# Reordering the SP queue's batch-0 output stores, batch-1 row loads and context pieces at the batch boundary

A Trainium2 kernel in raw Bass, reviewed for correctness before it was run.

## The reference

~~~python
import numpy as np
import jax
import jax.numpy as jnp
def _softmax(x, axis=-1):
    return jax.nn.softmax(x, axis=axis)
def _gelu(x):
    return jax.nn.gelu(x, approximate=True)
def _silu(x):
    return jax.nn.silu(x)
def _sigmoid(x):
    return jax.nn.sigmoid(x)
def _layernorm(x, axis=-1, eps=1e-05):
    m = jnp.mean(x, axis=axis, keepdims=True)
    v = jnp.var(x, axis=axis, keepdims=True)
    return (x - m) / jnp.sqrt(v + eps)
def _scatter_add(tgt, idx, src, axis=0):
    return tgt.at[idx].add(src)
def _segment_sum(src, seg, n):
    return jax.ops.segment_sum(src, seg, n)
kernel_name = 'mk_flamingo_gated_d1_seqx_r2_639a69'
def setup_inputs(seed: int=0):
    np.random.seed(seed)
    _w = jnp.asarray
    def _rec_inputs():
        import jax
        import jax.numpy as jnp
        _rk = jax.random.key(seed)
        x = -0.000125 + 0.9999 * jax.random.normal(jax.random.fold_in(_rk, 1), (2, 1024, 2048), jnp.float32)
        _lenS = 1024 - jax.random.randint(jax.random.fold_in(_rk, 7), (2,), 0, max(1, 1024 // 4) + 1, jnp.int32)
        _lenS2 = 2048 - jax.random.randint(jax.random.fold_in(_rk, 8), (2,), 0, max(1, 2048 // 4) + 1, jnp.int32)
        _ctx_4096P = jax.random.normal(jax.random.fold_in(_rk, 11), (2, 16, 2048), jnp.float32)
        _ctx_4096c = jax.random.dirichlet(jax.random.fold_in(_rk, 511), 0.3 * jnp.ones((16,), jnp.float32), (2, 2048))
        _ctx_4096t = jnp.einsum('bsk,bkd->bsd', _ctx_4096c, _ctx_4096P)
        _ctx_4096t = _ctx_4096t * jax.lax.rsqrt(jnp.mean(jnp.square(_ctx_4096t)) + 1e-12) * 0.953939
        ctx_4096 = -5.72187e-05 + 0.999849 * (_ctx_4096t + 0.3 * jax.random.normal(jax.random.fold_in(_rk, 611), (2, 2048, 2048), jnp.float32))
        _g = jax.random.normal(jax.random.fold_in(_rk, 9001), (2, 1), jnp.float32)
        _g = jnp.sign(_g) * jnp.maximum(jnp.abs(_g), 1.0) + (_g == 0) * 1.0
        g_xattn = _g[0]
        g_ffn = _g[1]
        return (x, ctx_4096, g_xattn, g_ffn)
    x, ctx_4096, g_xattn, g_ffn = _rec_inputs()
    def _L0_xattn_setup():
        import jax, jax.numpy as jnp
        import numpy as np
        QMIN = 0.0
        QMAX = 255.0
        def fake_quant(x, scale, zp):
            s = scale.reshape(())
            z = zp.reshape(())
            q = jnp.clip(jnp.round(x / s + z), QMIN, QMAX)
            return (q - z) * s
        key = jax.random.key(seed)
        k1, k2 = jax.random.split(key)
        B, M, K, N = (4, 1024, 2048, 2048)
        x1 = jax.random.normal(k1, (B, M, K), dtype=jnp.float32)
        x2 = jax.random.normal(k2, (B, K, N), dtype=jnp.float32)
        x1_scale = jnp.full((1,), 8.0 / 255.0, dtype=jnp.float32)
        x1_zp = jnp.full((1,), 128.0, dtype=jnp.float32)
        x2_scale = jnp.full((1,), 8.0 / 255.0, dtype=jnp.float32)
        x2_zp = jnp.full((1,), 128.0, dtype=jnp.float32)
        return {'x1': x1, 'x2': x2, 'x1_scale': x1_scale, 'x1_zp': x1_zp, 'x2_scale': x2_scale, 'x2_zp': x2_zp}
    _L0_xattn_all = _L0_xattn_setup()
    _L0_xattn_in = {k: v for k, v in _L0_xattn_all.items() if k in ('x1_scale', 'x1_zp', 'x2_scale', 'x2_zp')}
    del _L0_xattn_all
    def _L0_ffn_setup():
        import jax, jax.numpy as jnp
        import numpy as np
        EPS = 1e-05
        QN, QP = (-128.0, 127.0)
        key = jax.random.key(seed)
        kx, kw = jax.random.split(key)
        x = jax.random.normal(kx, (4, 1024, 2048), dtype=jnp.float32)
        weight = jax.random.normal(kw, (2048, 2048), dtype=jnp.float32)
        return {'x': x, 'weight': weight}
    _L0_ffn_all = _L0_ffn_setup()
    _L0_ffn_in = {k: v for k, v in _L0_ffn_all.items() if k in ('weight',)}
    del _L0_ffn_all
    return {'x': x, 'ctx_4096': ctx_4096, 'g_xattn': g_xattn, 'g_ffn': g_ffn, 'L0_xattn_x1_scale': _L0_xattn_in['x1_scale'], 'L0_xattn_x1_zp': _L0_xattn_in['x1_zp'], 'L0_xattn_x2_scale': _L0_xattn_in['x2_scale'], 'L0_xattn_x2_zp': _L0_xattn_in['x2_zp'], 'L0_ffn_weight': _L0_ffn_in['weight']}
def reference(x, ctx_4096, g_xattn, g_ffn, L0_xattn_x1_scale, L0_xattn_x1_zp, L0_xattn_x2_scale, L0_xattn_x2_zp, L0_ffn_weight):
    import jax
    import jax.numpy as jnp
    def _L0_xattn_ref(x1, x2, x1_scale, x1_zp, x2_scale, x2_zp):
        import jax, jax.numpy as jnp
        import numpy as np
        QMIN = 0.0
        QMAX = 255.0
        def fake_quant(x, scale, zp):
            s = scale.reshape(())
            z = zp.reshape(())
            q = jnp.clip(jnp.round(x / s + z), QMIN, QMAX)
            return (q - z) * s
        q1 = fake_quant(x1, x1_scale, x1_zp)
        q2 = fake_quant(x2, x2_scale, x2_zp)
        return jnp.matmul(q1, q2)
    def _L0_ffn_ref(x, weight):
        import jax, jax.numpy as jnp
        import numpy as np
        EPS = 1e-05
        QN, QP = (-128.0, 127.0)
        s = QP / jnp.clip(jnp.max(jnp.abs(x), axis=-1, keepdims=True), 1e-05, None)
        q = jnp.clip(jnp.round(x * s), QN, QP)
        xq = q / s
        scale_w = 1.0 / jnp.clip(jnp.mean(jnp.abs(weight)), EPS, None)
        tw = jnp.clip(jnp.round(weight * scale_w), -1.0, 1.0)
        out = jnp.einsum('bsi,oi->bso', xq, tw) / scale_w
        return out
    x = x + jnp.tanh(g_xattn[0]) * _L0_xattn_ref(_layernorm(x, axis=-1), ctx_4096, L0_xattn_x1_scale, L0_xattn_x1_zp, L0_xattn_x2_scale, L0_xattn_x2_zp)
    x = x + jnp.tanh(g_ffn[0]) * _L0_ffn_ref(_layernorm(x, axis=-1), L0_ffn_weight)
    return x
_drawn_inputs = setup_inputs
def setup_inputs(seed=0):
    import zlib
    import numpy as np
    out = dict(_drawn_inputs(seed))
    spreads = {}
    factors = {}
    for name, (base, spread) in spreads.items():
        noise = np.random.default_rng([zlib.crc32(name.encode()), seed]).standard_normal(out[name].shape)
        drawn = base * np.exp(spread * noise) if base else spread * noise
        out[name] = jnp.asarray(drawn.astype(out[name].dtype))
    for name, factor in factors.items():
        out[name] = (out[name] * factor).astype(out[name].dtype)
    return out
~~~

## The kernel before

This version passed the check below.

~~~python
import concourse.bass as bass
from concourse import mybir
from contextlib import ExitStack
def flamingo_gated_block(nc, x, ctx, g_xattn, g_ffn, s1, z1, s2, z2, weight, out):
    f32, bf16 = mybir.dt.float32, mybir.dt.bfloat16
    i8, i16, i32 = mybir.dt.int8, mybir.dt.int16, mybir.dt.int32
    ALU, ACT, AX = mybir.AluOpType, mybir.ActivationFunctionType, mybir.AxisListType
    P = 128
    B, S, D = x.shape
    M = S // P
    K = D // P
    NC = 512
    C = D // NC
    U = C * M
    KP = 2
    PIECES = K // KP
    PW = KP * NC
    NB = 4
    WT = D // P
    TP = 3
    HELD = WT // 2
    TPC = NC // P
    EPS, FLOOR, QP = 1e-5, 1e-5, 127.0
    assert K == WT and M == 2 * NB and K * P == D and ctx.shape == (B, D, D)
    def unit(b, ffn, c, m):
        return (2 * b + ffn) * U + (c // 2) * 2 * M + (m // NB) * 2 * NB + (c % 2) * NB + m % NB
    UPPER = C * PIECES
    AGAIN = UPPER + 2 * HELD
    LATER = AGAIN + 2 * HELD
    def ctx_item(piece):
        return piece if piece < UPPER else LATER + piece - UPPER
    def turn_ln1(b, m):
        return m if b == 0 else 4 * M + m
    def turn_ln2(b, m):
        if b == 1:
            return 5 * M + m
        return M + m if m < 2 else M + TPC + m if m < NB else 2 * M + m
    def turn_w(t):
        return M + 2 + t if t < TPC else M + NB + t if t < HELD else 2 * M + t
    def times(n):
        return sum(1 for i in range(n % TP, n + 1, TP) if not turn_w(HELD) <= i <= turn_w(WT - 1))
    def turned(n):
        return 16 * (n // 2 + 1)
    def again_item(t, half):
        return AGAIN + 2 * (t - HELD) + half
    LN1_OPS, LN2_OPS, PEAK_OPS = 8, 6, 6
    x_t = x.rearrange("b (m p) d -> (b m) p d", p=P)
    out_t = out.rearrange("b (m p) d -> (b m) p d", p=P)
    ctx_t = ctx.rearrange("b (g p i) n -> b g p i n", p=P, i=KP)
    w_t = weight.rearrange("(t p) i -> t p i", p=P)
    es = ExitStack()
    with es:
        def sb(name, shape, dt):
            return es.enter_context(nc.sbuf_tensor(name, shape, dt))
        def sem(name):
            return es.enter_context(nc.semaphore(name))
        h = sb("h", [P, M, D], f32)
        lhs = sb("lhs", [P, M, K, P], bf16)
        q2 = sb("q2", [P, 2, K, NC], bf16)
        tw = sb("tw", [P, C, K, NC], bf16)
        w_held = tw[:, :, :, :].rearrange("p c k n -> p (c k n)").bitcast(f32)
        ring = sb("ring", [P, NB, PW], f32)
        ctx_i8 = sb("ctx_i8", [P, NB, PW], i8)
        tile_i8 = sb("tile_i8", [P, TP, D], i8)
        turned_i8 = sb("turned_i8", [P, 2, D // 2], i16)
        smalls = sb("smalls", [P, 360], f32)
        taken = [0]
        def small(*shape):
            n = shape[0] * (shape[1] if len(shape) > 1 else 1)
            taken[0] += n
            ap = smalls[:, taken[0] - n:taken[0]]
            return ap.rearrange("p (a n) -> p a n", n=shape[1]) if len(shape) > 1 else ap
        raw = small(6)
        th = small(2)
        dz = small(2)
        inv_s = small(2)
        two_inv = small(1)
        gain1 = small(1)
        gate2 = small(1)
        minus_dz = small(2)
        rest = small(2, 2)
        parts = small(3).bitcast(bf16).rearrange("p (i z) -> p i z", z=2)
        odd = small(2)
        odd_sum = small(1)
        odd_zero = small(1).bitcast(i32)
        stats = small(M, 6 * C)
        a1, b1 = small(M), small(M)
        a2, b2 = small(M), small(M)
        half_amax = small(M)
        gain2 = small(M)
        mv, ve, sd, rs, tsd = ([small(2 if i == 0 else 1) for _ in range(2)] for i in range(5))
        hr1 = small(1)
        hr2, nb2 = small(M), small(M)
        amax = small(2)
        inv_amax = small(1)
        w_part = small(2 * HELD + HELD)
        w_sum = small(1)
        w_all = small(1)
        w_mean = small(1)
        w_scale = small(1)
        gate_w = small(1)
        acc = [es.enter_context(nc.psum_tensor(f"acc{i}", [P, NC], f32)) for i in range(NB)]
        spare = es.enter_context(nc.psum_tensor("spare", [P, D], f32))
        gates_in = sem("gates_in")
        quant_in = sem("quant_in")
        x0_in = [sem(f"x0_in{c}") for c in range(C)]
        x_in = [sem(f"x_in{j}") for j in range(NB)]
        ring_in = [sem(f"ring_in{j}") for j in range(NB)]
        held_in = [sem(f"held_in{t}") for t in range(HELD)]
        ring_used = [sem(f"ring_used{j}") for j in range(NB)]
        consts = sem("consts")
        zero_parts = sem("zero_parts")
        tanh_done = sem("tanh_done")
        ctx_ready = sem("ctx_ready")
        ln1 = sem("ln1")
        ln2 = sem("ln2")
        row_done = sem("row_done")
        sqrt1 = sem("sqrt1")
        sqrt2 = sem("sqrt2")
        peak = sem("peak")
        half_ln = sem("half_ln")
        i8_ready = [sem(f"i8_ready{j}") for j in range(TP)]
        turn_done = [sem(f"turn_done{j}") for j in range(2)]
        lhs_x = sem("lhs_x")
        lhs_h = sem("lhs_h")
        tw_ready = sem("tw_ready")
        held_abs = sem("held_abs")
        w_steps = sem("w_steps")
        w_all_done = sem("w_all_done")
        acc_done = sem("acc_done")
        acc_free = sem("acc_free")
        gain2_done = sem("gain2_done")
        stored = [sem(f"stored{j}") for j in range(NB)]
        block = es.enter_context(nc.Block())
        def flat(ap):
            return ap.rearrange("p a n -> p (a n)")
        def converted(n):
            for b in range(B):
                for m in range(M):
                    if n == turn_ln1(b, m):
                        return lhs_x, b * M + m + 1
                    if n == turn_ln2(b, m):
                        return lhs_h, b * M + m + 1
            return tw_ready, next(t for t in range(WT) if n == turn_w(t)) + 1
        def pairs_apart(n):
            return turned_i8[:, n % 2, :].bitcast(i8).rearrange("p (g q i) -> p g i q", q=P, i=2)
        def landed(eng, i):
            eng.wait_ge(ring_in[i % NB], 16 * (i // NB + 1))
        def overwritten(eng, t):
            if t % TPC == 0:
                for n in (turn_w(t // 2), turn_w(t // 2 + 1)):
                    eng.wait_ge(i8_ready[n % TP], times(n))
        def turn(eng, n):
            if n in (turn_ln2(0, 0), turn_ln1(1, 0), turn_ln2(1, 0)):
                eng.wait_ge(turn_done[(n - 1) % 2], turned(n - 1))
            if turn_w(HELD) <= n <= turn_w(WT - 1):
                for half in range(2):
                    i = again_item(HELD + n - turn_w(HELD), half)
                    eng.wait_ge(ring_used[i % NB], i // NB + 1)
            else:
                eng.wait_ge(i8_ready[n % TP], times(n))
            if n >= 2:
                eng.wait_ge(*converted(n - 2))
            eng.dma_start_transpose(turned_i8[:, n % 2, :].rearrange("p (g q) -> p g q", q=P),
                                    tile_i8[:, n % TP, :].bitcast(i16)).then_inc(turn_done[n % 2], 16)
        @block.sync
        def _(sp):
            loads = []
            def pace(landing, value, size):
                behind = 0
                for earlier, reached, its_size in reversed(loads):
                    if behind >= 2:
                        sp.wait_ge(earlier, reached)
                        break
                    behind += its_size
                loads.append((landing, value, size))
            def load_x(b, m):
                pace(x_in[m % NB], 32 * (2 * b + m // NB + (m % NB > 0)), 2)
                if m > NB:
                    sp.wait_ge(x_in[m % NB], 32 * (2 * b + 1))
                for cols in (slice(0, PW), slice(PW, D)):
                    sp.dma_start(h[:, m, cols], x_t[b * M + m][:, cols]).then_inc(x_in[m % NB], 16)
            def load_item(i, src):
                pace(ring_in[i % NB], 16 * (i // NB + 1), 1)
                if i >= NB:
                    sp.wait_ge(ring_used[i % NB], i // NB)
                place = ring[:, i % NB, :]
                sp.dma_start(place if len(src.shape) == 2 else place.rearrange("p (k n) -> p k n", k=KP),
                             src).then_inc(ring_in[i % NB], 16)
            def load_ctx(piece):
                b, c, p = piece // (C * PIECES), piece // PIECES % C, piece % PIECES
                load_item(ctx_item(piece), ctx_t[b, p, :, :, c * NC:(c + 1) * NC])
            def load_upper(first, n):
                load_item(first + n, w_t[HELD + n // 2][:, n % 2 * PW:(n % 2 + 1) * PW])
            def load_held(t):
                pace(held_in[t], 32, 2)
                for s in range(0, D, PW):
                    sp.dma_start(w_held[:, t * D + s:t * D + s + PW], w_t[t][:, s:s + PW]).then_inc(held_in[t], 16)
            def store(b, pair, m):
                cols = slice(pair * 2 * NC, (pair + 1) * 2 * NC)
                sp.wait_ge(acc_free, NB + 1 + unit(b, 1, 2 * pair + 1, m))
                sp.dma_start(out_t[b * M + m][:, cols], h[:, m, cols]).then_inc(stored[m % NB], 16)
            for c in range(C):
                sp.dma_start(h[:, 0, c * NC:(c + 1) * NC], x_t[0][:, c * NC:(c + 1) * NC]).then_inc(x0_in[c], 16)
            for n, v in enumerate((g_xattn, g_ffn)):
                sp.dma_start(raw[:, n:n + 1], v.rearrange("(a n) -> a n", a=1).to_broadcast([P, 1])).then_inc(gates_in, 16)
            def load_pieces(first, end):
                for piece in range(first, end):
                    load_ctx(piece)
            load_pieces(0, 2)
            load_x(0, 1)
            load_pieces(2, 5)
            load_x(0, 2)
            load_pieces(5, 8)
            load_x(0, 3)
            load_pieces(8, 12)
            load_x(0, 4)
            load_pieces(12, 16)
            for m in range(NB + 1, M):
                load_x(0, m)
            load_pieces(16, 20)
            for t in range(HELD):
                load_held(t)
            load_pieces(20, 32)
            for n in range(2 * HELD - 1):
                load_upper(UPPER, n)
            turn(sp, turn_ln2(0, 0))
            load_upper(UPPER, 2 * HELD - 1)
            turn(sp, turn_ln2(0, 1))
            for n in range(NB):
                load_upper(AGAIN, n)
            for t in range(TPC):
                turn(sp, turn_w(t))
            for m in range(2, NB):
                turn(sp, turn_ln2(0, m))
            for t in range(TPC, HELD):
                turn(sp, turn_w(t))
            for m in range(NB, M):
                turn(sp, turn_ln2(0, m))
            for t in range(HELD, WT):
                if t + 2 < WT:
                    for half in range(2):
                        load_upper(AGAIN, 2 * (t + 2 - HELD) + half)
                turn(sp, turn_w(t))
                if t % 2:
                    store(0, 0, t // 2 - NB)
            load_pieces(UPPER, UPPER + PIECES)
            for half in range(2):
                for j in range(NB + 1):
                    m = half * NB + j
                    if j < NB:
                        store(0, 1, m)
                    if j:
                        sp.wait_ge(stored[j - 1], 16 * 2 * (1 + half))
                        load_x(1, m - 1)
                if half == 0:
                    load_pieces(UPPER + PIECES, UPPER + 2 * PIECES)
                    for m in range(NB, M):
                        store(0, 0, m)
            load_pieces(UPPER + 2 * PIECES, UPPER + 4 * PIECES)
            for m in range(M):
                turn(sp, turn_ln2(1, m))
            with sp.Fori(0, 2) as pair:
                with sp.Fori(0, 2) as half:
                    for j in range(NB):
                        sp.wait_ge(acc_free, pair * (2 * M) + half * (2 * NB) + (NB + 1 + unit(1, 1, 1, j)))
                        cols = bass.ds(pair * (2 * NC), 2 * NC)
                        sp.dma_start(out_t[bass.ds(half * NB + (M + j), 1), :, cols].rearrange("o p d -> p (o d)"),
                                     flat(h[:, bass.ds(half * NB + j, 1), cols])).then_inc(stored[j], 16)
            for j in range(NB):
                sp.wait_ge(stored[j], 16 * B * 4)
        @block.gpsimd
        def _(pool):
            def quant(n, tile, scale, offset):
                if n >= TP:
                    pool.wait_ge(turn_done[(n - TP) % 2], turned(n - TP))
                nc.gpsimd.tensor_scalar(tile_i8[:, n % TP, :], tile, scale, offset,
                                        ALU.mult, ALU.add).then_inc(i8_ready[n % TP], 1)
            def quant1(b, m):
                pool.wait_ge(ln1, (b * M + m + 1) * LN1_OPS)
                quant(turn_ln1(b, m), h[:, m, :], a1[:, m:m + 1], b1[:, m:m + 1])
            def quant2(b, m):
                pool.wait_ge(peak, (b * M + m + 1) * PEAK_OPS)
                quant(turn_ln2(b, m), h[:, m, :], a2[:, m:m + 1], b2[:, m:m + 1])
            def ctx_quant(piece):
                i = ctx_item(piece)
                landed(pool, i)
                if piece >= NB:
                    pool.wait_ge(ctx_ready, piece - (NB - 1))
                nc.gpsimd.tensor_scalar(ctx_i8[:, piece % NB, :], ring[:, i % NB, :], inv_s[:, 1:2], dz[:, 1:2],
                                        ALU.mult, ALU.add).then_inc(ring_used[i % NB], 1)
            def held_quant(t):
                quant(turn_w(t), w_held[:, t * D:(t + 1) * D], w_scale[:, 0:1], 0.0)
            def again_quant(t):
                n = turn_w(t)
                pool.wait_ge(turn_done[(n - TP) % 2], turned(n - TP))
                for half in range(2):
                    i = again_item(t, half)
                    landed(pool, i)
                    nc.gpsimd.tensor_scalar(tile_i8[:, n % TP, half * PW:(half + 1) * PW], ring[:, i % NB, :],
                                            w_scale[:, 0:1], 0.0, ALU.mult, ALU.add).then_inc(ring_used[i % NB], 1)
            def step(count, ins):
                count[0] += 1
                ins.then_inc(zero_parts, 1)
                pool.wait_ge(zero_parts, count[0])
            pool.wait_ge(consts, 2)
            G, n = nc.gpsimd, [0]
            step(n, G.tensor_scalar(minus_dz[:, :], dz[:, :], -1.0, 0.0, ALU.mult, ALU.add))
            step(n, G.tensor_copy(parts[:, 0, :], minus_dz[:, :]))
            step(n, G.tensor_tensor(rest[:, 0, :], minus_dz[:, :], parts[:, 0, :], ALU.subtract))
            step(n, G.tensor_copy(parts[:, 1, :], rest[:, 0, :]))
            step(n, G.tensor_tensor(rest[:, 1, :], rest[:, 0, :], parts[:, 1, :], ALU.subtract))
            step(n, G.tensor_copy(parts[:, 2, :], rest[:, 1, :]))
            step(n, G.tensor_tensor(odd[:, :], dz[:, :], dz[:, :], ALU.mult))
            step(n, G.tensor_tensor(odd_sum[:, :], odd[:, 0:1], odd[:, 1:2], ALU.add))
            step(n, G.tensor_scalar(odd_zero[:, :], odd_sum[:, :], 0.0, None, ALU.is_gt))
            for m, pieces in enumerate(((1,), (3,), (5, 7), (8, 9))):
                for piece in pieces:
                    ctx_quant(piece)
                quant1(0, m)
            for piece in range(PIECES + 2, 2 * PIECES):
                ctx_quant(piece)
            for m in range(NB, M):
                quant1(0, m)
            for piece in range(2 * PIECES, 4 * PIECES):
                ctx_quant(piece)
            for m in range(2):
                quant2(0, m)
            pool.wait_ge(w_steps, 1)
            nc.gpsimd.partition_all_reduce(w_all[:, :], w_sum[:, :], P, bass.bass_isa.ReduceOp.add).then_inc(w_all_done, 1)
            pool.wait_ge(w_steps, 3)
            for t in range(1, TPC, 2):
                held_quant(t)
            for m in range(2, NB):
                quant2(0, m)
            for t in range(TPC + 1, HELD, 2):
                held_quant(t)
            for m in range(NB, M):
                quant2(0, m)
            for t in range(HELD + 1, WT, 2):
                again_quant(t)
            for half in range(2):
                for piece in range((4 + half) * PIECES, (5 + half) * PIECES):
                    ctx_quant(piece)
                for m in range(half * NB, (half + 1) * NB):
                    quant1(1, m)
            for piece in range(6 * PIECES, 8 * PIECES):
                ctx_quant(piece)
            for m in range(M):
                quant2(1, m)
        @block.scalar
        def _(act):
            for n, v in enumerate((z1, z2, s1, s2)):
                act.dma_start(raw[:, 2 + n:3 + n], v.rearrange("(a n) -> a n", a=1).to_broadcast([P, 1])).then_inc(quant_in, 16)
            act.wait_ge(gates_in, 2 * 16)
            nc.scalar.activation(th[:, :], raw[:, 0:2], ACT.Tanh).then_inc(tanh_done, 1)
            def ctx_quant(piece):
                i = ctx_item(piece)
                landed(act, i)
                if piece >= NB:
                    act.wait_ge(ctx_ready, piece - (NB - 1))
                nc.scalar.activation(ctx_i8[:, piece % NB, :], ring[:, i % NB, :], ACT.Identity,
                                     bias=dz[:, 1:2], scale=inv_s[:, 1:2]).then_inc(ring_used[i % NB], 1)
            def ctx_bf(piece):
                i, chunk, p = ctx_item(piece), piece // PIECES, piece % PIECES
                act.wait_ge(ring_used[i % NB], i // NB + 1)
                if chunk >= 2:
                    act.wait_ge(acc_done, unit((chunk - 2) // C, 0, (chunk - 2) % C, M - 1) + 1)
                nc.scalar.activation(flat(q2[:, chunk % 2, p * KP:(p + 1) * KP, :]), ctx_i8[:, piece % NB, :],
                                     ACT.Copy).then_inc(ctx_ready, 1)
            def ctx_chunk(chunk):
                for p in range(PIECES):
                    ctx_bf(chunk * PIECES + p)
            def deviation1(b, m):
                act.wait_ge(ln1, (b * M + m) * LN1_OPS + 3)
                nc.scalar.activation(sd[0][:, :], ve[0][:, :], ACT.Sqrt).then_inc(sqrt1, 1)
            def deviation2(b, m):
                act.wait_ge(ln2, (b * M + m) * LN2_OPS + 2)
                nc.scalar.activation(sd[1][:, :], ve[1][:, :], ACT.Sqrt).then_inc(sqrt2, 1)
            def halve(b, m):
                t = b * M + m
                act.wait_ge(ln2, (t + 1) * LN2_OPS)
                if t == 0:
                    act.wait_ge(held_abs, HELD)
                for s in range(2):
                    if t:
                        act.wait_ge(peak, (t - 1) * PEAK_OPS + s + 1)
                    cols = slice(s * PW, (s + 1) * PW)
                    nc.scalar.activation(spare[:, cols], h[:, m, cols], ACT.Identity,
                                         bias=nb2[:, m:m + 1], scale=hr2[:, m:m + 1]).then_inc(half_ln, 1)
            def ln_h_bf(b, m):
                n = turn_ln2(b, m)
                act.wait_ge(turn_done[n % 2], turned(n))
                act.wait_ge(acc_done, unit(b, 0, C - 1, m) + 1)
                nc.scalar.activation(lhs[:, m, :, :].rearrange("p (g i) q -> p g i q", i=2), pairs_apart(n),
                                     ACT.Copy).then_inc(lhs_h, 1)
            def upper_sum(*halves):
                for n in halves:
                    i = UPPER + n
                    landed(act, i)
                    place = ring[:, i % NB, :]
                    nc.scalar.activation(place, place, ACT.Abs, accum_out=w_part[:, n:n + 1]).then_inc(ring_used[i % NB], 1)
            def held_sum(t):
                act.wait_ge(held_in[t], 32)
                if t:
                    act.wait_ge(held_abs, t)
                nc.scalar.activation(spare[:, :], w_held[:, t * D:(t + 1) * D], ACT.Abs,
                                     accum_out=w_part[:, 2 * HELD + t:2 * HELD + t + 1]).then_inc(held_abs, 1)
            def held_quant(t):
                n = turn_w(t)
                act.wait_ge(turn_done[(n - TP) % 2], turned(n - TP))
                act.wait_ge(w_steps, 3)
                nc.scalar.activation(tile_i8[:, n % TP, :], w_held[:, t * D:(t + 1) * D], ACT.Identity,
                                     scale=w_scale[:, 0:1]).then_inc(i8_ready[n % TP], 1)
            def again_quant(t):
                n = turn_w(t)
                act.wait_ge(turn_done[(n - TP) % 2], turned(n - TP))
                for half in range(2):
                    i = again_item(t, half)
                    landed(act, i)
                    nc.scalar.activation(tile_i8[:, n % TP, half * PW:(half + 1) * PW], ring[:, i % NB, :], ACT.Identity,
                                         scale=w_scale[:, 0:1]).then_inc(ring_used[i % NB], 1)
            def weight_bf(t):
                c = t // TPC
                overwritten(act, t)
                n = turn_w(t)
                act.wait_ge(turn_done[n % 2], turned(n))
                nc.scalar.activation(tw[:, c, :, t % TPC * P:(t % TPC + 1) * P].rearrange("p (g i) q -> p g i q", i=2),
                                     pairs_apart(n), ACT.Sign).then_inc(tw_ready, 1)
            act.wait_ge(consts, 2)
            ctx_quant(0)
            deviation1(0, 0)
            ctx_bf(0)
            ctx_bf(1)
            ctx_quant(2)
            turn(act, turn_ln1(0, 0))
            ctx_bf(2)
            deviation1(0, 1)
            ctx_bf(3)
            ctx_quant(4)
            ctx_bf(4)
            turn(act, turn_ln1(0, 1))
            ctx_quant(6)
            deviation1(0, 2)
            ctx_bf(5)
            ctx_bf(6)
            ctx_bf(7)
            turn(act, turn_ln1(0, 2))
            ctx_bf(8)
            deviation1(0, 3)
            ctx_bf(9)
            ctx_bf(10)
            turn(act, turn_ln1(0, 3))
            ctx_bf(11)
            deviation1(0, 4)
            for piece in range(12, 16):
                ctx_bf(piece)
            turn(act, turn_ln1(0, NB))
            deviation1(0, NB + 1)
            for m in range(NB + 2, M):
                deviation1(0, m)
                turn(act, turn_ln1(0, m - 1))
            turn(act, turn_ln1(0, M - 1))
            for t in range(HELD - 2):
                held_sum(t)
            ctx_chunk(2)
            for t in range(HELD - 2, HELD):
                held_sum(t)
            ctx_chunk(3)
            upper_sum(*range(6))
            for m in range(NB):
                deviation2(0, m)
                upper_sum(6 + 3 * m)
                halve(0, m)
                upper_sum(*range(7 + 3 * m, min(9 + 3 * m, 2 * HELD)))
            for m in range(2):
                ln_h_bf(0, m)
                held_quant(2 * m)
            for t in range(TPC):
                weight_bf(t)
            held_quant(TPC)
            ln_h_bf(0, 2)
            for m in range(NB, M):
                deviation2(0, m)
                if m == NB:
                    ln_h_bf(0, 3)
                    held_quant(TPC + 2)
                halve(0, m)
            ln_h_bf(0, NB)
            again_quant(HELD)
            for m in range(NB + 1, M):
                ln_h_bf(0, m)
            for t in range(HELD, WT, 2):
                if t + 2 < WT:
                    again_quant(t + 2)
                weight_bf(t)
                weight_bf(t + 1)
            for half in range(2):
                ctx_chunk(4 + half)
                for j in range(NB):
                    m = half * NB + j
                    deviation1(1, m)
                    turn(act, turn_ln1(1, m))
            ctx_chunk(6)
            ctx_chunk(7)
            for m in range(M):
                deviation2(1, m)
                halve(1, m)
                if m >= 2:
                    ln_h_bf(1, m - 2)
            for m in range(M - 2, M):
                ln_h_bf(1, m)
        @block.tensor
        def _(pe):
            pe.wait_ge(zero_parts, 9)
            other_zero = pe.value_load(odd_zero[0:1, 0:1], min_val=0, max_val=1)
            def zero_point_terms(bank, m, cc):
                with pe.Fori(0, K) as k:
                    mk = lhs[:, bass.ds(m, 1), bass.ds(k, 1), :].rearrange("p a b n -> p (a b n)")
                    ck = q2[:, bass.ds(cc, 1), bass.ds(k, 1), :].rearrange("p a b n -> p (a b n)")
                    ones = [[parts[:, i, z:z + 1] for i in range(3)] for z in range(2)]
                    for i in range(3):
                        nc.tensor.matmul(bank, ones[0][i].to_broadcast([P, P]), ck, start=False, stop=False)
                        nc.tensor.matmul(bank, mk, ones[1][i].to_broadcast([P, NC]), start=False, stop=False)
                        for o in range(3):
                            nc.tensor.matmul(bank, ones[0][i].to_broadcast([P, P]), ones[1][o].to_broadcast([P, NC]),
                                             start=False, stop=False)
            for b in range(B):
                with pe.Fori(0, 2) as pair, pe.Fori(0, 2) as half, pe.Fori(0, 2) as cc:
                    for j in range(NB):
                        m = half * NB + j
                        pe.wait_ge(lhs_x, half * NB + (b * M + j + 1))
                        pe.wait_ge(acc_free, pair * (2 * M) + half * (2 * NB) + cc * NB + (unit(b, 0, 0, j) + 1))
                        for k in range(K):
                            if j == 0 and k % KP == 0:
                                pe.wait_ge(ctx_ready, pair * (2 * PIECES) + cc * PIECES + (b * C * PIECES + k // KP + 1))
                            if k == K - 1:
                                with pe.If(other_zero != 0):
                                    zero_point_terms(acc[j][:, :], m, cc)
                            done = nc.tensor.matmul(acc[j][:, :], flat(lhs[:, bass.ds(m, 1), k, :]), flat(q2[:, bass.ds(cc, 1), k, :]),
                                                    start=(k == 0), stop=(k == K - 1))
                        done.then_inc(acc_done, 1)
                with pe.Fori(0, 2) as pair, pe.Fori(0, 2) as half, pe.Fori(0, 2) as cc:
                    for j in range(NB):
                        m = half * NB + j
                        if b == 0 and j == 0:
                            pe.wait_ge(tw_ready, pair * (2 * TPC) + cc * TPC + TPC)
                        pe.wait_ge(lhs_h, half * NB + (b * M + j + 1))
                        pe.wait_ge(acc_free, pair * (2 * M) + half * (2 * NB) + cc * NB + (unit(b, 1, 0, j) + 1))
                        for k in range(K):
                            done = nc.tensor.matmul(acc[j][:, :], flat(lhs[:, bass.ds(m, 1), k, :]),
                                                    flat(tw[:, bass.ds(pair * 2 + cc, 1), k, :]),
                                                    start=(k == 0), stop=(k == K - 1))
                        done.then_inc(acc_done, 1)
        @block.vector
        def _(dve):
            V = nc.vector
            def step(count, s, ins):
                count[0] += 1
                ins.then_inc(s, 1)
                dve.wait_ge(s, count[0])
            V.memset(gate_w[:, :], 0.0).then_inc(acc_free, NB)
            dve.wait_ge(quant_in, 4 * 16)
            n_const = [0]
            step(n_const, consts, V.tensor_scalar(dz[:, :], raw[:, 2:4], -128.0, None, ALU.add))
            step(n_const, consts, V.reciprocal(inv_s[:, :], raw[:, 4:6]))
            step(n_const, consts, V.tensor_scalar(two_inv[:, :], inv_s[:, 0:1], 2.0, None, ALU.mult))
            def gains():
                dve.wait_ge(tanh_done, 1)
                n = n_const
                step(n, consts, V.tensor_scalar(gain1[:, :], th[:, 0:1], raw[:, 4:5], raw[:, 5:6], ALU.mult, ALU.mult))
                step(n, consts, V.tensor_scalar(gate2[:, :], th[:, 1:2], 2.0 / QP, None, ALU.mult))
            def half_rstd(n, s, i, out, done, count):
                dve.wait_ge(done, count)
                step(n, s, V.reciprocal(rs[i][:, :], sd[i][:, :]))
                step(n, s, V.scalar_tensor_tensor(out=tsd[i][:, :], in0=rs[i][:, :], scalar=ve[i][:, 0:1],
                                                  in1=sd[i][:, :], op0=ALU.mult, op1=ALU.add))
                step(n, s, V.reciprocal(out, tsd[i][:, :]))
            def ln_x_var(b, m):
                if b or m:
                    dve.wait_ge(x_in[m % NB], 32 * (2 * b + m // NB + (1 if m % NB else 0)))
                n = [(b * M + m) * LN1_OPS]
                for c in range(C):
                    if b == m == 0:
                        dve.wait_ge(x0_in[c], 16)
                    last = V.bn_stats(stats[:, m, 6 * c:6 * c + 6], h[:, m, c * NC:(c + 1) * NC])
                step(n, ln1, last)
                step(n, ln1, V.bn_aggr(mv[0][:, :], stats[:, m, :]))
                step(n, ln1, V.tensor_scalar(ve[0][:, :], mv[0][:, 1:2], EPS, None, ALU.add))
            def ln_x_scale(b, m):
                n = [(b * M + m) * LN1_OPS + 3]
                half_rstd(n, ln1, 0, hr1[:, :], sqrt1, b * M + m + 1)
                step(n, ln1, V.tensor_scalar(a1[:, m:m + 1], hr1[:, :], two_inv[:, 0:1], None, ALU.mult))
                step(n, ln1, V.scalar_tensor_tensor(out=b1[:, m:m + 1], in0=mv[0][:, 0:1], scalar=a1[:, m:m + 1], in1=dz[:, 0:1],
                                                    op0=ALU.mult, op1=ALU.subtract, reverse1=True))
            def ln_h_var(b, m):
                n = [(b * M + m) * LN2_OPS]
                dve.wait_ge(row_done, b * M + m + 1)
                step(n, ln2, V.bn_aggr(mv[1][:, :], stats[:, m, :]))
                step(n, ln2, V.tensor_scalar(ve[1][:, :], mv[1][:, 1:2], EPS, None, ALU.add))
            def ln_h_scale(b, m):
                n = [(b * M + m) * LN2_OPS + 2]
                half_rstd(n, ln2, 1, hr2[:, m:m + 1], sqrt2, b * M + m + 1)
                step(n, ln2, V.tensor_scalar(nb2[:, m:m + 1], mv[1][:, 0:1], hr2[:, m:m + 1], -1.0, ALU.mult, ALU.mult))
            def ln_h_max(b, m):
                t = b * M + m
                for s in range(2):
                    dve.wait_ge(half_ln, 2 * t + s + 1)
                    V.tensor_reduce(amax[:, s:s + 1], spare[:, s * PW:(s + 1) * PW], AX.X, ALU.max,
                                    apply_absolute_value=True).then_inc(peak, 1)
            def ln_h_peak(b, m):
                n = [(b * M + m) * PEAK_OPS + 2]
                dve.wait_ge(peak, n[0])
                step(n, peak, V.scalar_tensor_tensor(out=half_amax[:, m:m + 1], in0=amax[:, 0:1], scalar=FLOOR / 2,
                                                     in1=amax[:, 1:2], op0=ALU.max, op1=ALU.max))
                step(n, peak, V.reciprocal(inv_amax[:, :], half_amax[:, m:m + 1]))
                step(n, peak, V.tensor_scalar(a2[:, m:m + 1], hr2[:, m:m + 1], inv_amax[:, 0:1], QP, ALU.mult, ALU.mult))
                step(n, peak, V.tensor_scalar(b2[:, m:m + 1], nb2[:, m:m + 1], inv_amax[:, 0:1], QP, ALU.mult, ALU.mult))
            def ln_x_bf(b, m):
                n = turn_ln1(b, m)
                dve.wait_ge(turn_done[n % 2], turned(n))
                V.tensor_copy(lhs[:, m, :, :].rearrange("p (g i) q -> p g i q", i=2), pairs_apart(n)).then_inc(lhs_x, 1)
            def weight_bf(t):
                c = t // TPC
                overwritten(dve, t)
                n = turn_w(t)
                dve.wait_ge(turn_done[n % 2], turned(n))
                V.tensor_scalar(tw[:, c, :, t % TPC * P:(t % TPC + 1) * P].rearrange("p (g i) q -> p g i q", i=2),
                                pairs_apart(n), 1.0, -1.0, ALU.min, ALU.max).then_inc(tw_ready, 1)
            def add_xattn(b, c, m):
                u = unit(b, 0, c, m)
                hc = h[:, m, c * NC:(c + 1) * NC]
                dve.wait_ge(acc_done, u + 1)
                V.scalar_tensor_tensor(out=hc, in0=acc[m % NB][:, :], scalar=gain1[:, 0:1], in1=hc,
                                       op0=ALU.mult, op1=ALU.add).then_inc(acc_free, 1)
                dve.wait_ge(acc_free, u + NB + 1)
                last = V.bn_stats(stats[:, m, 6 * c:6 * c + 6], hc)
                if c == C - 1:
                    last.then_inc(row_done, 1)
            def add_ffn(b, c, m, u=None):
                if u is None:
                    u, hc, gain = unit(b, 1, c, m), h[:, m, c * NC:(c + 1) * NC], gain2[:, m:m + 1]
                    bank = acc[m % NB]
                    if c == 0:
                        V.tensor_scalar(gain, half_amax[:, m:m + 1], gate_w[:, 0:1], None, ALU.mult).then_inc(gain2_done, 1)
                        dve.wait_ge(gain2_done, b * M + m + 1)
                dve.wait_ge(acc_done, u + 1)
                V.scalar_tensor_tensor(out=hc, in0=bank[:, :], scalar=gain, in1=hc,
                                       op0=ALU.mult, op1=ALU.add).then_inc(acc_free, 1)
            w_n = [0]
            def weight_sum():
                dve.wait_ge(held_abs, HELD)
                for j in range(NB):
                    dve.wait_ge(ring_used[j], AGAIN // NB)
                step(w_n, w_steps, V.tensor_reduce(w_sum[:, :], w_part[:, :], AX.X, ALU.add))
            def weight_scale():
                dve.wait_ge(w_all_done, 1)
                step(w_n, w_steps, V.tensor_scalar(w_mean[:, :], w_all[:, :], 1.0 / (D * D), EPS, ALU.mult, ALU.max))
                step(w_n, w_steps, V.reciprocal(w_scale[:, :], w_mean[:, :]))
                step(w_n, w_steps, V.tensor_scalar(gate_w[:, :], w_mean[:, :], gate2[:, 0:1], None, ALU.mult))
            A, Z = range(NB), range(NB, M)
            def ln_h_step(b, m):
                ln_h_var(b, m)
                if m % NB:
                    ln_h_max(b, m - 1)
                ln_h_scale(b, m)
                if m % NB:
                    ln_h_peak(b, m - 1)
            def ln_h_last(b, m):
                ln_h_max(b, m)
                ln_h_peak(b, m)
            def ln_x(b, m):
                ln_x_var(b, m)
                ln_x_scale(b, m)
            for m in A:
                ln_x(0, m)
                if m == 0:
                    gains()
                else:
                    ln_x_bf(0, m - 1)
            add_xattn(0, 0, 0)
            ln_x(0, 4)
            ln_x_bf(0, NB - 1)
            add_xattn(0, 0, 1)
            add_xattn(0, 0, 2)
            ln_x(0, 5)
            add_xattn(0, 0, 3)
            ln_x(0, 6)
            ln_x_bf(0, 4)
            ln_x_var(0, 7)
            add_xattn(0, 1, 0)
            ln_x_scale(0, 7)
            ln_x_bf(0, 5)
            add_xattn(0, 1, 1)
            ln_x_bf(0, 6)
            add_xattn(0, 1, 2)
            ln_x_bf(0, 7)
            add_xattn(0, 1, 3)
            for c in (0, 1):
                for m in Z:
                    add_xattn(0, c, m)
            for m in A:
                add_xattn(0, 2, m)
            for m in A:
                add_xattn(0, 3, m)
                ln_h_step(0, m)
            weight_sum()
            add_xattn(0, 2, NB)
            weight_scale()
            for m in Z[1:]:
                add_xattn(0, 2, m)
            for m in Z:
                add_xattn(0, 3, m)
                if m == NB:
                    ln_h_last(0, NB - 1)
            ln_h_step(0, NB)
            weight_bf(TPC)
            weight_bf(TPC + 1)
            add_ffn(0, 0, 0)
            ln_h_last(0, NB)
            weight_bf(TPC + 2)
            weight_bf(TPC + 3)
            add_ffn(0, 0, 1)
            ln_h_var(0, NB + 1)
            ln_h_scale(0, NB + 1)
            for m in range(2, NB):
                add_ffn(0, 0, m)
                ln_h_step(0, NB + m)
            add_ffn(0, 1, 0)
            ln_h_last(0, M - 1)
            for m in A[1:]:
                add_ffn(0, 1, m)
            for m in Z:
                add_ffn(0, 0, m)
            for m in Z:
                add_ffn(0, 1, m)
            for c in (2, 3):
                for m in A:
                    add_ffn(0, c, m)
            for m in Z:
                add_ffn(0, 2, m)
                ln_x(1, m - NB)
                if m >= NB + 2:
                    ln_x_bf(1, m - NB - 2)
            for m in Z:
                add_ffn(0, 3, m)
                if m < NB + 2:
                    ln_x_bf(1, m - NB + 2)
            for m in A[:NB - 1]:
                add_xattn(1, 0, m)
            ln_x_var(1, NB)
            add_xattn(1, 0, NB - 1)
            ln_x_scale(1, NB)
            ln_x_var(1, NB + 1)
            add_xattn(1, 1, 0)
            ln_x_scale(1, NB + 1)
            ln_x_var(1, NB + 2)
            add_xattn(1, 1, 1)
            ln_x_scale(1, NB + 2)
            ln_x_bf(1, NB)
            ln_x_var(1, NB + 3)
            add_xattn(1, 1, 2)
            ln_x_scale(1, NB + 3)
            ln_x_bf(1, NB + 1)
            add_xattn(1, 1, 3)
            ln_x_bf(1, NB + 2)
            add_xattn(1, 0, NB)
            ln_x_bf(1, NB + 3)
            for m in Z[1:]:
                add_xattn(1, 0, m)
            for m in Z:
                add_xattn(1, 1, m)
            for m in A:
                add_xattn(1, 2, m)
            for m in A:
                add_xattn(1, 3, m)
                ln_h_step(1, m)
            add_xattn(1, 2, NB)
            ln_h_last(1, NB - 1)
            for m in Z[1:]:
                add_xattn(1, 2, m)
            for m in Z:
                add_xattn(1, 3, m)
                ln_h_step(1, m)
            add_ffn(1, 0, 0)
            ln_h_last(1, M - 1)
            for m in A[1:]:
                add_ffn(1, 0, m)
            for m in A:
                add_ffn(1, 1, m)
            for c in (0, 1):
                for m in Z:
                    add_ffn(1, c, m)
            for half in (A, Z):
                for c in (2, 3):
                    for m in half:
                        add_ffn(1, c, m)
_INS = ["x", "ctx_4096", "g_xattn", "g_ffn", "L0_xattn_x1_scale", "L0_xattn_x1_zp", "L0_xattn_x2_scale",
        "L0_xattn_x2_zp", "L0_ffn_weight"]
def kernel(**inputs):
    import numpy as np
    import concourse.bacc as bacc
    from concourse.bass_utils import run_bass_kernel_spmd
    nc = bacc.Bacc("TRN2", target_bir_lowering=False, num_devices=1, dynamic_dma_scratch_size=64)
    arrays, args = {}, []
    for name in _INS:
        a = np.ascontiguousarray(inputs[name])
        arrays[f"in_{name}"] = a
        args.append(nc.dram_tensor(f"in_{name}", a.shape, mybir.dt.from_np(a.dtype), kind="ExternalInput").ap())
    shape = np.asarray(inputs["x"]).shape
    out = nc.dram_tensor("out", shape, mybir.dt.float32, kind="ExternalOutput").ap()
    flamingo_gated_block(nc, args[0], args[1], args[2], args[3], args[4], args[5], args[6], args[7], args[8], out)
    return run_bass_kernel_spmd(nc, [arrays], core_ids=[0]).results[0]["out"]
~~~

## The change

The SP queue at the turn from batch 0 to batch 1 is rearranged so that the finished first-half columns of rows 4 to 7 are stored before the queue starts waiting for the second-half columns of rows 0 to 3. A helper `replace(first, end)` stores the last columns of each row and, one row behind, reloads that row of `h` with batch 1's `x`. The second context chunk of batch 1 is split around the first two of the upper rows, so their `x` arrives earlier and the context loads fill the remaining waits.

~~~diff
--- before.py
+++ after.py
@@ -244,20 +244,22 @@
                 turn(sp, turn_w(t))
                 if t % 2:
                     store(0, 0, t // 2 - NB)
             load_pieces(UPPER, UPPER + PIECES)
-            for half in range(2):
-                for j in range(NB + 1):
-                    m = half * NB + j
-                    if j < NB:
+            for m in range(NB, M):
+                store(0, 0, m)
+            def replace(first, end):
+                for m in range(first, end + 1):
+                    if m < end:
                         store(0, 1, m)
-                    if j:
-                        sp.wait_ge(stored[j - 1], 16 * 2 * (1 + half))
+                    if m > first:
+                        sp.wait_ge(stored[(m - 1) % NB], 16 * 2 * (1 + (m - 1) // NB))
                         load_x(1, m - 1)
-                if half == 0:
-                    load_pieces(UPPER + PIECES, UPPER + 2 * PIECES)
-                    for m in range(NB, M):
-                        store(0, 0, m)
+            replace(0, NB)
+            load_pieces(UPPER + PIECES, UPPER + PIECES + NB)
+            replace(NB, NB + 2)
+            load_pieces(UPPER + PIECES + NB, UPPER + 2 * PIECES)
+            replace(NB + 2, M)
             load_pieces(UPPER + 2 * PIECES, UPPER + 4 * PIECES)
             for m in range(M):
                 turn(sp, turn_ln2(1, m))
             with sp.Fori(0, 2) as pair:
~~~

## The check

The check is the build for the chip, then a run in the instruction-level simulator with its race detector on. The run must end, and the outputs must be finite and agree with the reference within bounds. The ways it can end:

A. it passes
B. a data race: two accesses to the same memory (SBUF, PSUM or DRAM) that nothing orders, a PSUM bank conflict among them
C. a semaphore race: a wait that different increments can meet, or an increment or clear that is not ordered with a wait and can change what the wait sees
D. deadlock or hang: instructions wait on each other for ever, whether the build finds the cycle, the simulator stops, or the run times out
E. NaN or inf turns up in an output or on the way
F. wrong values: finite, but they differ from the reference by more than the check allows
G. a read of memory that was never written or still holds another tile's data, or an access out of bounds
H. the build refuses the kernel: no space, an operand or instruction that the hardware rules do not allow, or a check of the builder such as low-precision accumulation
I. the chip stops the program with an error

## The review, before the run

Only the order of SP's DMA stream changes. What can break is the reuse of rows of `h`, the counts on `stored`, `x_in` and `ring_in`, and the cross-engine waiting order.

**`stored[j]` and the reuse of `h[:, m, :]` (least trust).** `stored[m % NB]` is shared by rows `j` and `j + NB`, and every store adds 16. `replace` guards the reload with `sp.wait_ge(stored[(m - 1) % NB], 16 * 2 * (1 + (m - 1) // NB))`. That is 32 for rows 0–3 and 64 for rows 4–7.

In the old order, `stored[0]` had received only `store(0, 0, 0)` and `store(0, 1, 0)` at the first wait. The value 32 therefore meant that both had landed.

In the new order, `for m in range(NB, M): store(0, 0, m)` runs before `replace(0, NB)`. At the first wait, `stored[0]` has three contributors: `store(0, 0, 0)`, `store(0, 0, 4)` and `store(0, 1, 0)`, 48 in all. The wait still asks for 32.

`store(0, 0, 0)` with either of the other two can meet it. `store(0, 0, 4)` waits for `acc_free` at 4+1+44 = 49 and `store(0, 1, 0)` for 57, so the count normally stands at 32 before the last store is issued. The wait then proves nothing about `store(0, 1, 0)`.

`load_x(1, 0)` follows and writes `h[:, 0, 1024:2048]`, which `store(0, 1, 0)` may still be reading. Rows 1–3 have the same fault.

No other wait orders the two. `pace` waits only for loads. `acc_free` orders the store's start after DVE, not its end. Sharing the SP queue does not help this wait: the Trainium skill's page on DMA bandwidth and descriptors says completion is not FIFO per issuing engine, and warns against two in-flight DMAs sharing a semaphore. The wait needed is 48.

For rows 4–7, all four stores on the semaphore have been issued and 64 is the full total, so that wait is sound. The final `16 * B * 4` = 128 still equals eight stores per semaphore.

**How it would be reported.** The wait of 32 with 48 outstanding is ambiguous in itself, and it executes before the load that overlaps the store. The rest of the kernel avoids this pattern: `x0_in[c]` and `held_in[t]` have one semaphore per load, and `if m > NB: sp.wait_ge(x_in[...])` keeps two row loads from sharing a count. A detector that treats DMA completions as unordered stops at the wait. One that treats them as FIFO may report the overlap on `h`.

**`x_in`.** Batch 1 gives 64/96 on slot 0 and 96/128 on slots 1–3. Rows 5–7 first wait for 96. Row 4 relies on `store(0, 1, 4)` waiting for `acc_free` 65, which DVE reaches only after `ln_x(1, 0)` has consumed the 64. Safe.

**`pace` and the ring.** Every paced wait names a load already issued. Each ring slot's next load waits for `ring_used` at `i // NB`. Splitting chunk 5 as 40–43 and 44–47 keeps item order. Safe.

**Deadlock.** `store(0, 0, 4..7)` needs units 44–47, earlier than unit 52 for `store(0, 1, 0)`. `store(0, 1, 4)` needs unit 60. Before that unit DVE needs `x` rows 0–3 of batch 1 and the transposes of rows 0 and 1, which need only chunk 4. Those loads are all issued earlier on SP. Pieces 44–47 need pieces 40–43 consumed, which follows `quant1(1, 0..3)` on Pool and depends on no later store. No cycle found.

**Other users of `h`.** DVE's last write to a row, `add_ffn(0, 3, m)`, precedes its store through `acc_free`. Pool and ACT readers of a row in batch 0 finished before the FFN units of that row.

**Shapes, indices, numerics, build.** No slice, dtype, operand or arithmetic changes. `replace` covers rows 0–7 exactly once.

Wrong values would need the load to overtake the store in simulated time. The ambiguous wait executes before the load, so the detector should speak first.

A 3%, B 40%, C 52%, D 2%, E 0%, F 2%, G 1%, H 0%, I 0%

Forecast: C

## The result

The version failed with a semaphore race.

~~~text
SemaphoreRace: SP (I-417) waits for semaphore $151 stored0 >= 32, which can be met by SP (I-405) (incremented it to 32) and also by SP (I-413) (incremented it to 48): on hardware the wait may pass after either.
~~~

## The repair

A later version passed the same check. Against the failing version:

~~~diff
--- before.py
+++ after.py
@@ -252,7 +252,7 @@
                     if m < end:
                         store(0, 1, m)
                     if m > first:
-                        sp.wait_ge(stored[(m - 1) % NB], 16 * 2 * (1 + (m - 1) // NB))
+                        sp.wait_ge(stored[(m - 1) % NB], 16 * (3 + (m - 1) // NB))
                         load_x(1, m - 1)
             replace(0, NB)
             load_pieces(UPPER + PIECES, UPPER + PIECES + NB)
~~~

## Why

**The lines at fault.** The stores of rows 4–7, columns 0–1023, were moved ahead of the row replacement: `for m in range(NB, M): store(0, 0, m)` now runs before `replace(0, NB)`. The wait inside `replace` kept its old total: `sp.wait_ge(stored[(m - 1) % NB], 16 * 2 * (1 + (m - 1) // NB))`. That is 32 for rows 0–3.

**The counts.** `store` ends in `.then_inc(stored[m % NB], 16)`, so rows 0 and 4 share `stored[0]`. In code order its increments before the first wait on `stored` in `replace` are:

- `store(0, 0, 0)`, in the loop over `t`: 16.
- `store(0, 0, 4)`, in the moved loop: 32.
- `store(0, 1, 0)`, first trip of `replace(0, NB)`: 48.

The second trip issues `store(0, 1, 1)`, which counts on `stored[1]`. It then waits for `stored[0] >= 32` and calls `load_x(1, 0)`.

In the version before, only `store(0, 0, 0)` and `store(0, 1, 0)` came ahead of that wait. So 32 was the full total there and meant that both had landed.

**How the message arises.** It names two increments of `stored0`, to 32 and to 48, for a wait on 32. By the count above, I-405 is `store(0, 0, 4)` and I-413 is `store(0, 1, 0)`. Their numbers differ by eight, which fits four stores of one wait and one DMA each.

The wait can pass with `store(0, 0, 0)` and either one of the other two stores landed. The two it has to prove are `store(0, 0, 0)` and `store(0, 1, 0)`, because `load_x(1, 0)` rewrites all of `h[:, 0, :]`, and those stores read columns 0–1023 and 1024–2047 of the same row. Each store's own wait on `acc_free` orders only its start after DVE, not its end. The checker objects to the ambiguous wait and stops there.

Rows 1–3 run the same arithmetic on `stored[1]` to `stored[3]`. The message shows only `stored0`, so reports for the others are not run.

**The repair.** The wait becomes `16 * (3 + (m - 1) // NB)`.

- Rows 0–3 wait for 48. Exactly three stores have been issued on the semaphore by then, since `store(0, 1, 4)` and its siblings come only in the later `replace` calls. Nothing less than all three can meet 48.
- Rows 4–7 wait for 64, as before. All four batch-0 stores on the semaphore are issued by then.

This cures the fault rather than silencing the check. A wait for the full total proves that both stores of the row have finished before the row is overwritten.

**What has nothing to do with it.** The repair leaves the moved store loop, the rest of the `replace` helper, the split of the second context chunk at `UPPER + PIECES + NB`, and the final wait for `16 * B * 4` as they were, and that version passed. The early stores are harmless once the wait counts them.

**Not settled.** The report does not say which increment let the wait pass in the simulated run. Nor does it show whether the load and the store actually overlapped in time, or whether a conflict on `h` would have been reported next.

## On a chip

The wait would be unsound on a chip too: the Trainium skill's page on DMA bandwidth and descriptors says that DMAs in flight on one semaphore can satisfy a wait before the intended transfer has landed, and the code then overwrites a row that a store may still be reading, which could put batch-1 `x` into the output. Whether that damage occurs is not shown. The same page says that within one engine's queue an earlier descriptor has finished reading once a later one completes, and the store and the load both go out on SP over 128 partitions, which may hide the overlap; but it also says that sharing a queue or engine is no substitute for the semaphore wait.

## The review in hindsight

The review named the fault and the letter. The deciding step was listing every increment on `stored[0]` ahead of the first wait: "At the first wait, `stored[0]` has three contributors", and setting 48 against the 32 in the wait. It also gave the value that the repair uses, "The wait needed is 48", and cleared rows 4–7 correctly.

It weighed a memory race at 40% against 52% for the semaphore race. What tipped it was that the ambiguous wait executes before the overlapping load and that the rest of the kernel avoids such waits; the tool stopped at exactly that wait.

One sentence leaves something out: "Sharing the SP queue does not help". The page it relies on denies ordering of completions, but it does guarantee that an earlier descriptor on the same engine's queue has finished reading when a later one completes. That bears on how likely the harm is on a chip, not on the printed verdict on the wait; the page still says that a shared queue does not replace the semaphore wait.

## What to carry to other kernels

When DMAs are reordered, list for every semaphore they count on all increments issued before each wait, and compare the sum with the waited value. A wait on a semaphore shared by several DMAs in flight does not by itself prove a particular one if it asks for less than the full total that may have been issued by then. Moving one store earlier can make an unchanged wait wrong, so recompute the constants of the waits that stay in place, or give each transfer its own semaphore.
